# Feature-first layouts built by 32×32 VectorE transposes and a DRAM round trip instead of TensorE transposes, with the main loop rescheduled around the new latency

A Trainium2 kernel in Tile, reviewed for correctness before it was run.

## The reference

~~~python
import numpy as np
import jax
import jax.numpy as jnp
def _softmax(x, axis=-1):
    return jax.nn.softmax(x, axis=axis)
def _gelu(x):
    return jax.nn.gelu(x, approximate=True)
def _silu(x):
    return jax.nn.silu(x)
def _sigmoid(x):
    return jax.nn.sigmoid(x)
def _layernorm(x, axis=-1, eps=1e-05):
    m = jnp.mean(x, axis=axis, keepdims=True)
    v = jnp.var(x, axis=axis, keepdims=True)
    return (x - m) / jnp.sqrt(v + eps)
def _scatter_add(tgt, idx, src, axis=0):
    return tgt.at[idx].add(src)
def _segment_sum(src, seg, n):
    return jax.ops.segment_sum(src, seg, n)
kernel_name = 'mk_seq_preln_d1_jaxref_r2_288565'
def setup_inputs(seed: int=0):
    np.random.seed(seed)
    _w = jnp.asarray
    def _L0_attn_setup():
        import jax, jax.numpy as jnp
        import numpy as np
        D_MODEL = 512
        N_HEADS = 16
        D_HEAD = D_MODEL // N_HEADS
        EPS = 1e-05
        def _forward(x, ln_g, ln_b, W_qkv, b_qkv, W_gate, b_gate, W_proj, b_proj):
            B, T, D = x.shape
            H, d = (N_HEADS, D_HEAD)
            mu = jnp.mean(x, axis=-1, keepdims=True)
            var = jnp.mean((x - mu) ** 2, axis=-1, keepdims=True)
            x_norm = (x - mu) * jax.lax.rsqrt(var + EPS) * ln_g + ln_b
            qkv = x_norm @ W_qkv + b_qkv
            q, k, v = jnp.split(qkv, 3, axis=-1)
            gate = jax.nn.sigmoid(x @ W_gate + b_gate)
            gate = gate / (jnp.mean(gate, axis=-1, keepdims=True) + EPS)
            q = (q * gate).reshape(B, T, H, d)
            k = (k * gate).reshape(B, T, H, d)
            v = v.reshape(B, T, H, d)
            q = jax.nn.relu(q.astype(jnp.float32)) ** 2 + EPS
            k = jax.nn.relu(k.astype(jnp.float32)) ** 2 + EPS
            v = v.astype(jnp.float32)
            qT = jnp.transpose(q, (1, 0, 2, 3))
            kT = jnp.transpose(k, (1, 0, 2, 3))
            vT = jnp.transpose(v, (1, 0, 2, 3))
            def step(carry, inp):
                kv_s, k_s = carry
                q_t, k_t, v_t = inp
                kv_s = kv_s + k_t[..., :, None] * v_t[..., None, :]
                k_s = k_s + k_t
                num = jnp.einsum('bhd,bhdm->bhm', q_t, kv_s)
                den = jnp.einsum('bhd,bhd->bh', q_t, k_s)[..., None] + EPS
                return ((kv_s, k_s), num / den)
            init = (jnp.zeros((B, H, d, d), jnp.float32), jnp.zeros((B, H, d), jnp.float32))
            _, outT = jax.lax.scan(step, init, (qT, kT, vT))
            out = jnp.transpose(outT, (1, 0, 2, 3)).astype(x.dtype).reshape(B, T, D)
            return out @ W_proj + b_proj
        key = jax.random.key(seed)
        ks = jax.random.split(key, 7)
        B, T = (4, 1024)
        s = 1.0 / np.sqrt(D_MODEL)
        return {'x': jax.random.normal(ks[0], (B, T, D_MODEL), dtype=jnp.float32), 'ln_g': jnp.ones((D_MODEL,), jnp.float32), 'ln_b': jnp.zeros((D_MODEL,), jnp.float32), 'W_qkv': jax.random.normal(ks[1], (D_MODEL, 3 * D_MODEL), jnp.float32) * s, 'b_qkv': jnp.zeros((3 * D_MODEL,), jnp.float32), 'W_gate': jax.random.normal(ks[2], (D_MODEL, D_MODEL), jnp.float32) * s, 'b_gate': jnp.zeros((D_MODEL,), jnp.float32), 'W_proj': jax.random.normal(ks[3], (D_MODEL, D_MODEL), jnp.float32) * s, 'b_proj': jnp.zeros((D_MODEL,), jnp.float32)}
    _L0_attn_in = _L0_attn_setup()
    def _L0_ffn_setup():
        import jax, jax.numpy as jnp
        import numpy as np
        D_MODEL, D_FF, RANK = (512, 2048, 128)
        B, S = (4, 2048)
        key = jax.random.key(seed)
        ks = jax.random.split(key, 7)
        return {'x': jax.random.normal(ks[0], (B, S, D_MODEL), dtype=jnp.float32), 'U1': jax.random.normal(ks[1], (D_MODEL, RANK), dtype=jnp.float32) * 0.02, 'V1': jax.random.normal(ks[2], (RANK, D_FF), dtype=jnp.float32) * 0.02, 'b1': jnp.zeros((D_FF,), dtype=jnp.float32), 'U2': jax.random.normal(ks[3], (D_FF, RANK), dtype=jnp.float32) * 0.02, 'V2': jax.random.normal(ks[4], (RANK, D_MODEL), dtype=jnp.float32) * 0.02, 'b2': jnp.zeros((D_MODEL,), dtype=jnp.float32)}
    _L0_ffn_in = _L0_ffn_setup()
    _d = {'L0_attn_x': _L0_attn_in['x'], 'L0_attn_ln_g': _L0_attn_in['ln_g'], 'L0_attn_ln_b': _L0_attn_in['ln_b'], 'L0_attn_W_qkv': _L0_attn_in['W_qkv'], 'L0_attn_b_qkv': _L0_attn_in['b_qkv'], 'L0_attn_W_gate': _L0_attn_in['W_gate'], 'L0_attn_b_gate': _L0_attn_in['b_gate'], 'L0_attn_W_proj': _L0_attn_in['W_proj'], 'L0_attn_b_proj': _L0_attn_in['b_proj'], 'L0_ffn_U1': _L0_ffn_in['U1'], 'L0_ffn_V1': _L0_ffn_in['V1'], 'L0_ffn_b1': _L0_ffn_in['b1'], 'L0_ffn_U2': _L0_ffn_in['U2'], 'L0_ffn_V2': _L0_ffn_in['V2'], 'L0_ffn_b2': _L0_ffn_in['b2']}
    _x0 = _d['L0_attn_x']
    _d['L0_attn_x'] = jax.random.normal(jax.random.fold_in(jax.random.key(seed), 1), (4, 2048, 512), dtype=_x0.dtype)
    del _x0
    return _d
def reference(L0_attn_x, L0_attn_ln_g, L0_attn_ln_b, L0_attn_W_qkv, L0_attn_b_qkv, L0_attn_W_gate, L0_attn_b_gate, L0_attn_W_proj, L0_attn_b_proj, L0_ffn_U1, L0_ffn_V1, L0_ffn_b1, L0_ffn_U2, L0_ffn_V2, L0_ffn_b2):
    def _L0_attn_ref(x, ln_g, ln_b, W_qkv, b_qkv, W_gate, b_gate, W_proj, b_proj):
        import jax, jax.numpy as jnp
        import numpy as np
        D_MODEL = 512
        N_HEADS = 16
        D_HEAD = D_MODEL // N_HEADS
        EPS = 1e-05
        def _forward(x, ln_g, ln_b, W_qkv, b_qkv, W_gate, b_gate, W_proj, b_proj):
            B, T, D = x.shape
            H, d = (N_HEADS, D_HEAD)
            mu = jnp.mean(x, axis=-1, keepdims=True)
            var = jnp.mean((x - mu) ** 2, axis=-1, keepdims=True)
            x_norm = (x - mu) * jax.lax.rsqrt(var + EPS) * ln_g + ln_b
            qkv = x_norm @ W_qkv + b_qkv
            q, k, v = jnp.split(qkv, 3, axis=-1)
            gate = jax.nn.sigmoid(x @ W_gate + b_gate)
            gate = gate / (jnp.mean(gate, axis=-1, keepdims=True) + EPS)
            q = (q * gate).reshape(B, T, H, d)
            k = (k * gate).reshape(B, T, H, d)
            v = v.reshape(B, T, H, d)
            q = jax.nn.relu(q.astype(jnp.float32)) ** 2 + EPS
            k = jax.nn.relu(k.astype(jnp.float32)) ** 2 + EPS
            v = v.astype(jnp.float32)
            qT = jnp.transpose(q, (1, 0, 2, 3))
            kT = jnp.transpose(k, (1, 0, 2, 3))
            vT = jnp.transpose(v, (1, 0, 2, 3))
            def step(carry, inp):
                kv_s, k_s = carry
                q_t, k_t, v_t = inp
                kv_s = kv_s + k_t[..., :, None] * v_t[..., None, :]
                k_s = k_s + k_t
                num = jnp.einsum('bhd,bhdm->bhm', q_t, kv_s)
                den = jnp.einsum('bhd,bhd->bh', q_t, k_s)[..., None] + EPS
                return ((kv_s, k_s), num / den)
            init = (jnp.zeros((B, H, d, d), jnp.float32), jnp.zeros((B, H, d), jnp.float32))
            _, outT = jax.lax.scan(step, init, (qT, kT, vT))
            out = jnp.transpose(outT, (1, 0, 2, 3)).astype(x.dtype).reshape(B, T, D)
            return out @ W_proj + b_proj
        return _forward(x, ln_g, ln_b, W_qkv, b_qkv, W_gate, b_gate, W_proj, b_proj)
    def _L0_ffn_ref(x, U1, V1, b1, U2, V2, b2):
        import jax, jax.numpy as jnp
        import numpy as np
        D_MODEL, D_FF, RANK = (512, 2048, 128)
        B, S = (4, 2048)
        P = jnp.einsum('bsd,dr->bsr', x, U1)
        H = jax.nn.gelu(jnp.einsum('bsr,rf->bsf', P, V1) + b1)
        Q = jnp.einsum('bsf,fr->bsr', H, U2)
        return jnp.einsum('bsr,rd->bsd', Q, V2) + b2
    x = L0_attn_x
    x = x + _L0_attn_ref(_layernorm(x, axis=-1), L0_attn_ln_g, L0_attn_ln_b, L0_attn_W_qkv, L0_attn_b_qkv, L0_attn_W_gate, L0_attn_b_gate, L0_attn_W_proj, L0_attn_b_proj)
    x = x + _L0_ffn_ref(_layernorm(x, axis=-1), L0_ffn_U1, L0_ffn_V1, L0_ffn_b1, L0_ffn_U2, L0_ffn_V2, L0_ffn_b2)
    return x
_drawn_inputs = setup_inputs
def setup_inputs(seed=0):
    import zlib
    import numpy as np
    out = dict(_drawn_inputs(seed))
    spreads = {'L0_attn_ln_g': (1.0, 0.2),
     'L0_attn_ln_b': (0.0, 0.1),
     'L0_attn_b_qkv': (0.0, 0.1),
     'L0_attn_b_gate': (0.0, 0.8),
     'L0_attn_b_proj': (0.0, 0.1),
     'L0_ffn_b1': (0.0, 0.8),
     'L0_ffn_b2': (0.0, 0.594)}
    factors = {'L0_ffn_U1': 5.451, 'L0_ffn_V1': 5.467, 'L0_ffn_U2': 3.935, 'L0_ffn_V2': 4.232}
    for name, (base, spread) in spreads.items():
        noise = np.random.default_rng([zlib.crc32(name.encode()), seed]).standard_normal(out[name].shape)
        drawn = base * np.exp(spread * noise) if base else spread * noise
        out[name] = jnp.asarray(drawn.astype(out[name].dtype))
    for name, factor in factors.items():
        out[name] = (out[name] * factor).astype(out[name].dtype)
    return out
~~~

## The kernel before

This version passed the check below.

~~~python
from contextlib import ExitStack
import concourse.bass as bass
import concourse.tile as tile
from concourse import mybir
from concourse._compat import with_exitstack
from concourse.masks import make_identity, make_upper_triangular
F32 = mybir.dt.float32
AF = mybir.ActivationFunctionType
ALU = mybir.AluOpType
AX = mybir.AxisListType
P = 128
EPS = 1e-5
@with_exitstack
def tile_linear_attention_block(
    ctx: ExitStack,
    tc: tile.TileContext,
    x: bass.AP,
    ln_g: bass.AP,
    ln_b: bass.AP,
    w_qkv: bass.AP,
    b_qkv: bass.AP,
    w_gate: bass.AP,
    b_gate: bass.AP,
    w_proj: bass.AP,
    b_proj: bass.AP,
    u1: bass.AP,
    v1: bass.AP,
    b1: bass.AP,
    u2: bass.AP,
    v2: bass.AP,
    b2: bass.AP,
    out: bass.AP,
):
    nc = tc.nc
    B, T, D = x.shape
    DH = 32
    H = D // DH
    NK = D // P
    HG = P // DH
    FF = v1.shape[1]
    NF = FF // P
    R = u1.shape[1]
    NJ = 4
    BT = NJ * P
    NC = B * T // P
    NBLK = NC // NJ
    SEQ = T // P
    assert D == 512 and R == P and T % BT == 0
    xf = x.flatten_outer_dims()
    of = out.flatten_outer_dims()
    const = ctx.enter_context(tc.tile_pool(name="const", bufs=1))
    xp = ctx.enter_context(tc.tile_pool(name="xp", bufs=16))
    work = ctx.enter_context(tc.tile_pool(name="work", bufs=1))
    psum = ctx.enter_context(tc.tile_pool(name="psum", bufs=1, space=bass.MemoryType.PSUM))
    def bank(name):
        return psum.tile([P, 512], F32, tag="bank", bufs=6, name=name)
    x_of = {}
    def load_x(c):
        t = xp.tile([P, D], F32, tag="x", name=f"x_{c}")
        nc.sync.dma_start(t, xf[bass.ts(c, P), :])
        x_of[c] = t
    def columns(src, n, name):
        t = const.tile([P, n], F32, tag=name, name=name)
        nc.scalar.dma_start(t, src.rearrange("(k p) -> p k", p=P))
        return t
    def weights(src, name, cols=1):
        k, n = src.shape[0] // P, src.shape[1]
        t = const.tile([P, k, n], F32, tag=name, name=name)
        step = max(1, k // 4)
        pieces = []
        for m in range(cols):
            at = slice(m * n // cols, (m + 1) * n // cols)
            for c in range(0, k, step):
                pieces.append(
                    lambda c=c, at=at: nc.sync.dma_start(
                        t[:, c : c + step, at],
                        src[c * P : (c + step) * P, at].rearrange("(k p) n -> p k n", p=P),
                    )
                )
        return t, pieces
    def load(pieces):
        for piece in pieces:
            piece()
    load_x(0)
    g_col = columns(ln_g, NK, "g_col")
    b_col = columns(ln_b, NK, "b_col")
    def row(src, tag, bufs, name):
        t = work.tile([1, D], F32, tag=tag, bufs=bufs, name=name)
        nc.scalar.dma_start(t, src.unsqueeze(0))
        return t
    bg_one = row(b_gate, "a", 4, "bg_one")
    bqkv_one = [row(b_qkv[bass.ts(n, D)], "a", 4, f"bqkv_one_{n}") for n in range(3)]
    bp_one = row(b_proj, "oT", 1, "bp_one")
    b2_one = row(b2, "pT", 1, "b2_one")
    b1_col = columns(b1, NF, "b1_col")
    wg, pieces = weights(w_gate, "wg")
    load(pieces)
    for c in range(1, NJ):
        load_x(c)
    wqkv, pieces = weights(w_qkv, "wqkv", cols=3)
    load(pieces)
    load_x(NJ)
    wp, pieces = weights(w_proj, "wp")
    load(pieces)
    for c in range(NJ + 1, NJ + 2):
        load_x(c)
    u1_sb, pieces = weights(u1, "u1_sb")
    load(pieces)
    v1_sb, pieces = weights(v1, "v1_sb")
    load(pieces)
    u2_sb, pieces = weights(u2, "u2_sb")
    load(pieces)
    v2_sb, pieces = weights(v2, "v2_sb")
    load(pieces)
    ident = const.tile([P, P], F32, tag="ident", name="ident")
    make_identity(nc, ident)
    causal = const.tile([P, P], F32, tag="causal", name="causal")
    make_upper_triangular(nc, causal, val=1.0, diag=True)
    own_head = const.tile([P, P], F32, tag="own_head", name="own_head")
    nc.gpsimd.memset(own_head, 0.0)
    for r in range(HG):
        nc.gpsimd.memset(own_head[r * DH : (r + 1) * DH, r * DH : (r + 1) * DH], 1.0)
    keep = const.tile([P, NK, P + 1], F32, tag="keep", name="keep")
    nc.gpsimd.memset(keep, 1.0)
    nc.gpsimd.memset(keep[:, :, 0:1], 0.0)
    eps_col = const.tile([P, 1], F32, tag="eps_col", name="eps_col")
    nc.gpsimd.memset(eps_col, EPS)
    def new_moments(name):
        return work.tile([P, NJ, nc.vector.BN_AGGR_DIM], F32, tag="mv", bufs=5, name=name)
    def moments(src, mv, j):
        st = work.tile([P, nc.vector.BN_STATS_DIM], F32, tag="st", bufs=4, name="st")
        nc.vector.bn_stats(st, src)
        nc.vector.bn_aggr(mv[:, j, :], st)
    def inverse_deviation(var, tag, name):
        n = var.shape[-1]
        sd = work.tile([P, NJ], F32, tag="sd", bufs=4, name=f"sd_{name}")
        nc.scalar.activation(sd[:, 0:n], var, AF.Sqrt, bias=eps_col)
        rs = work.tile([P, NJ], F32, tag=tag, bufs=5, name=f"{tag}_{name}")
        nc.vector.reciprocal(rs[:, 0:n], sd[:, 0:n])
        return rs[:, 0:n]
    def normalizer(mean, rs, name):
        n = rs.shape[-1]
        shift = work.tile([P, NJ], F32, tag="shift", bufs=6, name=f"shift_{name}")
        nc.vector.scalar_tensor_tensor(shift[:, 0:n], mean, -1.0, rs, ALU.mult, ALU.mult)
        return rs, shift
    def normalized(src, norm, j, name):
        t = work.tile([P, D], F32, tag="xn", bufs=6, name=name)
        rs, shift = norm
        nc.scalar.activation(
            t, src, AF.Identity, scale=rs[:, j : j + 1], bias=shift[:, j : j + 1]
        )
        return t
    def features_first(src, name):
        ps = bank(name)
        for k in range(NK):
            nc.tensor.transpose(ps[:, bass.ts(k, P)], src[:, bass.ts(k, P)], ident)
        return ps.rearrange("p (g t) -> p g t", t=P)
    first_norm = {}
    def first_norm_factors(chunks, mv):
        at = slice(chunks[0] % NJ, chunks[-1] % NJ + 1)
        name = str(chunks[0])
        rs = inverse_deviation(mv[:, at, 1], "rs_o", name)
        norm = normalizer(mv[:, at, 0], rs, f"o{name}")
        inner = work.tile([P, NJ], F32, tag="inner", bufs=2, name=f"inner_{name}")
        inner = inner[:, 0 : len(chunks)]
        nc.vector.tensor_tensor(inner, mv[:, at, 1], rs, ALU.mult)
        nc.vector.tensor_tensor(inner, inner, rs, ALU.mult)
        scale = inverse_deviation(inner, "scale", name)
        for n, c in enumerate(chunks):
            first_norm[c] = norm, n, scale[:, n : n + 1]
    xlT_of = {}
    def normalize_chunk(c):
        norm, n, _ = first_norm[c]
        xl = normalized(x_of[c], norm, n, f"xl_{c}")
        t = work.tile([P, NK, P], F32, tag="xlT", bufs=NJ, name=f"xlT_{c}")
        def transposes():
            nc.scalar.copy(t, features_first(xl, f"ps_xl_{c}"))
            xlT_of[c] = t
        return transposes
    def project(c, w, col, name):
        ps = bank(name)
        for k in range(NK):
            nc.tensor.matmul(
                ps,
                xlT_of[c][:, k, :],
                w[:, k, col : col + D],
                start=(k == 0),
                stop=(k == NK - 1),
            )
        return ps
    def temp(name):
        return work.tile([P, D], F32, tag="tmp", bufs=2, name=name)
    def gate_of(c):
        ps = project(c, wg, 0, f"ps_g_{c}")
        gate = work.tile([P, D], F32, tag="gate", bufs=NJ, name=f"gate_{c}")
        nc.vector.tensor_add(gate, ps, bg_row)
        total = work.tile([P, 1], F32, tag="total", bufs=NJ, name=f"total_{c}")
        nc.scalar.activation(gate, gate, AF.Sigmoid, accum_out=total)
        rg = work.tile([P, 1], F32, tag="rg", bufs=NJ, name=f"rg_{c}")
        return gate, total, rg
    def gate_factor(total, rg):
        nc.vector.tensor_scalar(rg, total, 1.0 / D, EPS, ALU.mult, ALU.add)
        nc.vector.reciprocal(rg, rg)
    def squares_of(c, n, gate, rg):
        ps = project(c, wqkv, n * D, f"ps_qk_{c}_{n}")
        t = temp(f"qk_{c}_{n}")
        nc.vector.scalar_tensor_tensor(
            t, ps, first_norm[c][2], bqkv_row[:, n * D : (n + 1) * D], ALU.mult, ALU.add
        )
        nc.vector.scalar_tensor_tensor(t, t, 0.0, gate, ALU.max, ALU.mult)
        sq = work.tile([P, D], F32, tag="qk"[n], bufs=2, name=f"{'qk'[n]}_{c}")
        nc.scalar.activation(sq, t, AF.Square, scale=rg)
        return sq
    def values_of(c):
        scale = first_norm[c][2]
        ps = project(c, wqkv, 2 * D, f"ps_v_{c}")
        v = work.tile([P, D], F32, tag="v", bufs=2, name=f"v_{c}")
        nc.vector.scalar_tensor_tensor(
            v, ps, scale, bqkv_row[:, 2 * D : 3 * D], ALU.mult, ALU.add
        )
        return v
    state = {"S": None, "sums": None, "bank": None}
    def transposed(c, q, k):
        qT = work.tile([P, NK, P], F32, tag="qT", bufs=2, name=f"qT_{c}")
        kT = work.tile([P, NK, P + 1], F32, tag="kT", bufs=2, name=f"kT_{c}")
        if c % SEQ == 0:
            nc.gpsimd.memset(kT[:, :, 0:1], 0.0)
        else:
            nc.gpsimd.tensor_copy(kT[:, :, 0:1], state["sums"][:, :, P : P + 1])
        nc.scalar.activation(
            kT[:, :, 1 : P + 1], features_first(k, f"ps_kT_{c}"), AF.Identity, bias=eps_col
        )
        nc.scalar.activation(qT, features_first(q, f"ps_qT_{c}"), AF.Identity, bias=eps_col)
        nc.gpsimd.tensor_scalar_add(k, k, EPS)
        sums = work.tile([P, NK, P + 1], F32, tag="sums", bufs=2, name=f"sums_{c}")
        flat = "p g t -> p (g t)"
        nc.vector.tensor_tensor_scan(
            sums.rearrange(flat),
            keep.rearrange(flat),
            kT.rearrange(flat),
            0.0,
            ALU.mult,
            ALU.add,
        )
        state["sums"] = sums
        qs = work.tile([P, NK, P], F32, tag="qsum", name=f"qsum_{c}")
        nc.gpsimd.tensor_mul(qs, qT, sums[:, :, 1 : P + 1])
        return qT, kT, qs
    def scores_of(c, qT, kT):
        ps = [bank(f"ps_a_{c}_{r}") for r in range(HG)]
        for g in range(NK):
            for r in range(HG):
                rows = slice(r * DH, (r + 1) * DH)
                nc.tensor.matmul(
                    ps[r][:, bass.ts(g, P)],
                    kT[rows, g, 1 : P + 1],
                    qT[rows, g, :],
                    start=True,
                    stop=True,
                )
        scores = []
        for r in range(HG):
            a = work.tile([P, NK, P], F32, tag="a", bufs=4, name=f"a_{c}_{r}")
            nc.vector.tensor_tensor(
                a,
                ps[r].rearrange("p (g t) -> p g t", t=P),
                causal.unsqueeze(1).to_broadcast([P, NK, P]),
                ALU.mult,
            )
            scores.append(a)
        return scores
    def inverse_denominators(c, qs):
        back = work.tile([P, H, DH], F32, tag="back", name=f"back_{c}")
        nc.vector.transpose(back.rearrange("p n d -> p (n d)"), qs.rearrange("p g t -> p (g t)"))
        den = work.tile([P, H], F32, tag="den", bufs=2, name=f"den_{c}")
        nc.vector.reduce_sum(den, back, axis=AX.X)
        nc.vector.tensor_scalar_add(den, den, EPS)
        nc.vector.reciprocal(den, den)
        inv = work.tile([P, NK, P], F32, tag="inv", bufs=2, name=f"inv_{c}")
        nc.vector.transpose(
            inv.rearrange("p g t -> p (g t)"), den.unsqueeze(2).to_broadcast([P, H, DH])
        )
        return inv
    def weighted(c, scores, qT, k, v, inv):
        S = state["S"]
        first = c % SEQ == 0
        num = bank(f"ps_n_{c}")
        if not first:
            for g in range(NK):
                nc.tensor.matmul(
                    num[:, bass.ts(g, P)],
                    S[:, g, :],
                    qT[:, g, :],
                    start=(g == 0),
                    stop=False,
                    skip_group_check=True,
                )
        for g in range(NK):
            for r in range(HG):
                h = g * HG + r
                nc.tensor.matmul(
                    num[r * DH : (r + 1) * DH, bass.ts(g, P)],
                    v[:, h * DH : (h + 1) * DH],
                    scores[r][:, g, :],
                    start=first and g == 0,
                    stop=True,
                    skip_group_check=True,
                )
        oT = work.tile([P, NK, P], F32, tag="oT", name=f"oT_{c}")
        nc.vector.tensor_tensor(oT, num.rearrange("p (g t) -> p g t", t=P), inv, ALU.mult)
        if c % SEQ != SEQ - 1:
            if first:
                state["bank"] = psum.tile([P, 512], F32, tag="S", name=f"ps_S_{c}")
            for g in range(NK):
                nc.tensor.matmul(
                    state["bank"][:, bass.ts(g, P)],
                    k[:, bass.ts(g, P)],
                    v[:, bass.ts(g, P)],
                    start=first and g == 0,
                    stop=True,
                    skip_group_check=True,
                )
            new = work.tile([P, NK, P], F32, tag="S", bufs=2, name=f"S_{c}")
            nc.vector.tensor_tensor(
                new,
                state["bank"].rearrange("p (g e) -> p g e", e=P),
                own_head.unsqueeze(1).to_broadcast([P, NK, P]),
                ALU.mult,
            )
            state["S"] = new
        return oT
    def project_out(c, oT, mv):
        ps = bank(f"ps_p_{c}")
        for g in range(NK):
            nc.tensor.matmul(ps, oT[:, g, :], wp[:, g, :], start=(g == 0), stop=(g == NK - 1))
        xt = x_of[c]
        nc.vector.tensor_add(xt, ps, xt)
        moments(xt, mv, c % NJ)
    def feed_forward(b, mv):
        rs = inverse_deviation(mv[:, :, 1], "rs_f", str(b))
        norm = normalizer(mv[:, :, 0], rs, f"f{b}")
        held = {"h": {}}
        x2 = []
        def normalize(j):
            xt = x_of[b * NJ + j]
            x2.append(normalized(xt, norm, j, f"x2_{b}_{j}"))
            nc.gpsimd.tensor_add(xt, xt, b2_row)
        x2T = [work.tile([P, BT], F32, tag=f"x2T{k}", name=f"x2T_{b}_{k}") for k in range(NK)]
        def turn(k):
            ps = bank(f"ps_x2_{b}_{k}")
            for j in range(NJ):
                nc.tensor.transpose(ps[:, bass.ts(j, P)], x2[j][:, bass.ts(k, P)], ident)
            nc.scalar.copy(x2T[k], ps)
        def down():
            ps = bank(f"ps_P_{b}")
            for k in range(NK):
                nc.tensor.matmul(ps, u1_sb[:, k, :], x2T[k], start=(k == 0), stop=(k == NK - 1))
            held["p"] = work.tile([P, BT], F32, tag="pT", name=f"pT_{b}")
            nc.vector.tensor_copy(held["p"], ps)
            held["q"] = psum.tile([P, BT], F32, tag="acc", name=f"ps_Q_{b}")
        def hidden(f):
            ps = bank(f"ps_h_{b}_{f}")
            nc.tensor.matmul(ps, v1_sb[:, 0, bass.ts(f, P)], held["p"], start=True, stop=True)
            h = work.tile([P, BT], F32, tag="h", bufs=3, name=f"h_{b}_{f}")
            nc.scalar.activation(h, ps, AF.Gelu_apprx_tanh, bias=b1_col[:, f : f + 1])
            held["h"][f] = h
        def gather(f):
            nc.tensor.matmul(
                held["q"], u2_sb[:, f, :], held["h"].pop(f), start=(f == 0), stop=(f == NF - 1)
            )
        def both(f):
            if f < NF:
                hidden(f)
            if f >= 2:
                gather(f - 2)
            if f == NF + 1:
                held["qs"] = work.tile([P, BT], F32, tag="qs", name=f"qs_{b}")
                nc.vector.tensor_copy(held["qs"], held["q"])
        def up(j):
            c = b * NJ + j
            ps = bank(f"ps_u_{c}")
            nc.tensor.matmul(ps, held["qs"][:, bass.ts(j, P)], v2_sb[:, 0, :], start=True, stop=True)
            xt = x_of.pop(c)
            nc.vector.tensor_add(xt, ps, xt)
            nc.sync.dma_start(of[bass.ts(c, P), :], xt)
        return [lambda j=j: normalize(j) for j in range(NJ)], (
            [lambda k=k: turn(k) for k in range(NK)]
            + [down]
            + [lambda f=f: both(f) for f in range(NF + 2)]
            + [lambda j=j: up(j) for j in range(NJ)]
        )
    rest = []
    def pump(n):
        for _ in range(min(n, len(rest))):
            rest.pop(0)()
    ones = const.tile([1, P], F32, tag="ones", name="ones")
    nc.gpsimd.memset(ones, 1.0)
    wide = work.tile([P, NK, P], F32, tag="qs", name="wide")
    nc.vector.tensor_copy(wide, b_col.unsqueeze(2).to_broadcast([P, NK, P]))
    bg_row = const.tile([P, D], F32, tag="bg_row", name="bg_row")
    bqkv_row = const.tile([P, 3 * D], F32, tag="bqkv_row", name="bqkv_row")
    bp_row = const.tile([P, D], F32, tag="bp_row", name="bp_row")
    b2_row = const.tile([P, D], F32, tag="b2_row", name="b2_row")
    def spread(to, one, name):
        ps = bank(name)
        nc.tensor.matmul(ps, ones, one, start=True, stop=True)
        nc.vector.tensor_copy(to, ps)
    def fold_norm(n):
        cols = slice(n * D, (n + 1) * D)
        ps = bank(f"ps_b_{n}")
        nc.tensor.matmul(ps, ones, bqkv_one[n], start=True, stop=False)
        for k in range(NK):
            nc.tensor.matmul(ps, wide[:, k, :], wqkv[:, k, cols], start=False, stop=(k == NK - 1))
        nc.vector.tensor_copy(bqkv_row[:, cols], ps)
        for k in range(NK):
            nc.vector.tensor_scalar_mul(wqkv[:, k, cols], wqkv[:, k, cols], g_col[:, k : k + 1])
    mv = new_moments("mv_0")
    gates = {}
    spread(bg_row, bg_one, "ps_bg")
    for c in range(NJ):
        moments(x_of[c], mv, c)
        first_norm_factors([c], mv)
        normalize_chunk(c)()
        gates[c] = gate_of(c)
    for c in range(NJ):
        gate_factor(*gates[c][1:])
    for n in range(3):
        fold_norm(n)
    spread(bp_row, bp_one, "ps_bp")
    spread(b2_row, b2_one, "ps_b2")
    mv_first = mv_second = None
    ready = None
    waiting = []
    for c in range(NC + 1):
        b, j = divmod(c, NJ)
        live = c < NC
        def spare():
            if waiting:
                waiting.pop(0)()
        if live:
            gate, total, rg = gates[c] if c in gates else gate_of(c)
        if ready is not None:
            q_, k_, v_, qT, kT, qs = ready
            scores = scores_of(c - 1, qT, kT)
            inv = inverse_denominators(c - 1, qs)
        if live:
            if c not in gates:
                gate_factor(total, rg)
            q = squares_of(c, 0, gate, rg)
        spare()
        pump(1)
        if ready is not None:
            oT = weighted(c - 1, scores, qT, k_, v_, inv)
        if live:
            k = squares_of(c, 1, gate, rg)
        else:
            pump(2)
        spare()
        if ready is not None:
            if (c - 1) % NJ == 0:
                mv_second = new_moments(f"mv2_{b}")
            nc.gpsimd.tensor_add(x_of[c - 1], x_of[c - 1], bp_row)
            project_out(c - 1, oT, mv_second)
        turn = None
        if live:
            v = values_of(c)
            spare()
            n = c + NJ
            if n < NC:
                if j == 0:
                    mv_first = new_moments(f"mv_{b + 1}")
                moments(x_of[n], mv_first, j)
                if j == NJ - 1:
                    first_norm_factors(range(n - j, n + 1), mv_first)
            if NJ <= c + 1 < NC:
                turn = normalize_chunk(c + 1)
            if c + 6 < NC:
                load_x(c + 6)
        if c > NJ and j == 1:
            rest += ahead
        pump(6)
        if live:
            if turn is not None:
                turn()
            qT, kT, qs = transposed(c, q, k)
            ready = q, k, v, qT, kT, qs
        if c >= NJ and j == 0:
            waiting, ahead = feed_forward(b - 1, mv_second)
            spare()
    while waiting:
        waiting.pop(0)()
    rest += ahead
    pump(len(rest))
_INS = [
    "L0_attn_x",
    "L0_attn_ln_g",
    "L0_attn_ln_b",
    "L0_attn_W_qkv",
    "L0_attn_b_qkv",
    "L0_attn_W_gate",
    "L0_attn_b_gate",
    "L0_attn_W_proj",
    "L0_attn_b_proj",
    "L0_ffn_U1",
    "L0_ffn_V1",
    "L0_ffn_b1",
    "L0_ffn_U2",
    "L0_ffn_V2",
    "L0_ffn_b2",
]
_OUTS = [((4, 2048, 512), "float32")]
def kernel(**inputs):
    import numpy as _np
    import concourse.bacc as _bacc
    import concourse.tile as _tile
    from concourse import mybir as _mybir
    from concourse.bass_utils import run_bass_kernel_spmd as _run
    nc = _bacc.Bacc("TRN2", target_bir_lowering=False, num_devices=1)
    arrays, args = {}, []
    for name in _INS:
        a = _np.ascontiguousarray(inputs[name])
        arrays[f"in_{name}_dram"] = a
        args.append(
            nc.dram_tensor(
                f"in_{name}_dram", a.shape, _mybir.dt.from_np(a.dtype), kind="ExternalInput"
            ).ap()
        )
    for i, (shape, dtype) in enumerate(_OUTS):
        dt = _mybir.dt.from_np(_np.dtype(dtype))
        args.append(nc.dram_tensor(f"out_{i}_dram", shape, dt, kind="ExternalOutput").ap())
    with _tile.TileContext(nc) as tc:
        tile_linear_attention_block(tc, *args)
    r = _run(nc, [arrays], core_ids=[0])
    got = tuple(r.results[0][f"out_{i}_dram"] for i in range(len(_OUTS)))
    return got[0]
~~~

## The change

The change takes the steady-state transposes of the normalized input, queries, keys and feed-forward input off TensorE, PSUM and the ScalarE evacuation. VectorE transposes each 32×32 block, one DMA writes the result to a DRAM tile, and four DMAs read it back with the partition blocks in feature order. The consumers read the new `[P, NQ, NK, DH]` or `[P, NQ, DH, NK]` layouts through strided views. Normalization, moments and the feed-forward pieces move to other points of the loop so that the round trip is hidden, and the buffer counts are rebalanced to fit.

~~~diff
--- before.py
+++ after.py
@@ -48,11 +48,12 @@
     assert D == 512 and R == P and T % BT == 0
     xf = x.flatten_outer_dims()
     of = out.flatten_outer_dims()
     const = ctx.enter_context(tc.tile_pool(name="const", bufs=1))
-    xp = ctx.enter_context(tc.tile_pool(name="xp", bufs=16))
+    xp = ctx.enter_context(tc.tile_pool(name="xp", bufs=17))
     work = ctx.enter_context(tc.tile_pool(name="work", bufs=1))
     psum = ctx.enter_context(tc.tile_pool(name="psum", bufs=1, space=bass.MemoryType.PSUM))
+    dram = ctx.enter_context(tc.tile_pool(name="dram", bufs=1, space=bass.MemoryType.DRAM))
     def bank(name):
         return psum.tile([P, 512], F32, tag="bank", bufs=6, name=name)
     x_of = {}
     def load_x(c):
@@ -143,9 +144,9 @@
         shift = work.tile([P, NJ], F32, tag="shift", bufs=6, name=f"shift_{name}")
         nc.vector.scalar_tensor_tensor(shift[:, 0:n], mean, -1.0, rs, ALU.mult, ALU.mult)
         return rs, shift
     def normalized(src, norm, j, name):
-        t = work.tile([P, D], F32, tag="xn", bufs=6, name=name)
+        t = work.tile([P, D], F32, tag="xn", bufs=2, name=name)
         rs, shift = norm
         nc.scalar.activation(
             t, src, AF.Identity, scale=rs[:, j : j + 1], bias=shift[:, j : j + 1]
         )
@@ -154,8 +155,22 @@
         ps = bank(name)
         for k in range(NK):
             nc.tensor.transpose(ps[:, bass.ts(k, P)], src[:, bass.ts(k, P)], ident)
         return ps.rearrange("p (g t) -> p g t", t=P)
+    NQ = P // DH
+    def turned(src, to, name, order="k t"):
+        st = work.tile([P, NQ, P], F32, tag="blocks", bufs=3, name=f"blocks_{name}")
+        nc.vector.transpose(
+            st.rearrange(f"p j ({order}) -> p k j t", t=DH),
+            src.rearrange("p (k j m) -> p k j m", k=NK, m=DH),
+        )
+        dr = dram.tile([P, NQ, P], F32, tag="dr", bufs=6, name=f"dr_{name}")
+        nc.sync.dma_start(dr, st)
+        for i in range(NQ):
+            nc.sync.dma_start(
+                to[:, i].rearrange("p a b -> p (a b)"),
+                dr[i * DH : (i + 1) * DH].rearrange("m j f -> j m f"),
+            )
     first_norm = {}
     def first_norm_factors(chunks, mv):
         at = slice(chunks[0] % NJ, chunks[-1] % NJ + 1)
         name = str(chunks[0])
@@ -171,19 +186,23 @@
     xlT_of = {}
     def normalize_chunk(c):
         norm, n, _ = first_norm[c]
         xl = normalized(x_of[c], norm, n, f"xl_{c}")
-        t = work.tile([P, NK, P], F32, tag="xlT", bufs=NJ, name=f"xlT_{c}")
-        def transposes():
-            nc.scalar.copy(t, features_first(xl, f"ps_xl_{c}"))
-            xlT_of[c] = t
-        return transposes
+        t = work.tile([P, NQ, DH, NK], F32, tag="xlT", bufs=NJ, name=f"xlT_{c}")
+        xlT_of[c] = t
+        if c < NJ:
+            ps = features_first(xl, f"ps_xl_{c}")
+            nc.scalar.copy(
+                t.rearrange("p i t k -> p k (i t)"), ps
+            )
+        else:
+            turned(xl, t, f"xl_{c}", "t k")
     def project(c, w, col, name):
         ps = bank(name)
         for k in range(NK):
             nc.tensor.matmul(
                 ps,
-                xlT_of[c][:, k, :],
+                xlT_of[c][:, :, :, k].rearrange("p i t -> p (i t)"),
                 w[:, k, col : col + D],
                 start=(k == 0),
                 stop=(k == NK - 1),
             )
@@ -219,20 +238,30 @@
             v, ps, scale, bqkv_row[:, 2 * D : 3 * D], ALU.mult, ALU.add
         )
         return v
     state = {"S": None, "sums": None, "bank": None}
-    def transposed(c, q, k):
-        qT = work.tile([P, NK, P], F32, tag="qT", bufs=2, name=f"qT_{c}")
+    def turn_queries(c, q):
+        nc.scalar.activation(q, q, AF.Identity, bias=eps_col)
+        qT = work.tile([P, NQ, NK, DH], F32, tag="qT", bufs=2, name=f"qT_{c}")
+        turned(q, qT, f"q_{c}")
+        return qT
+    def turn_keys(c, k):
+        t = work.tile([P, NQ, NK, DH], F32, tag="kq", name=f"kq_{c}")
+        turned(k, t, f"k_{c}")
+        nc.gpsimd.tensor_scalar_add(k, k, EPS)
+        return t
+    def sums_of(c, kq, qT):
         kT = work.tile([P, NK, P + 1], F32, tag="kT", bufs=2, name=f"kT_{c}")
         if c % SEQ == 0:
             nc.gpsimd.memset(kT[:, :, 0:1], 0.0)
         else:
             nc.gpsimd.tensor_copy(kT[:, :, 0:1], state["sums"][:, :, P : P + 1])
         nc.scalar.activation(
-            kT[:, :, 1 : P + 1], features_first(k, f"ps_kT_{c}"), AF.Identity, bias=eps_col
-        )
-        nc.scalar.activation(qT, features_first(q, f"ps_qT_{c}"), AF.Identity, bias=eps_col)
-        nc.gpsimd.tensor_scalar_add(k, k, EPS)
+            kT[:, :, 1 : P + 1].rearrange("p k (i t) -> p k i t", t=DH),
+            kq.rearrange("p i k t -> p k i t"),
+            AF.Identity,
+            bias=eps_col,
+        )
         sums = work.tile([P, NK, P + 1], F32, tag="sums", bufs=2, name=f"sums_{c}")
         flat = "p g t -> p (g t)"
         nc.vector.tensor_tensor_scan(
             sums.rearrange(flat),
@@ -243,19 +272,23 @@
             ALU.add,
         )
         state["sums"] = sums
         qs = work.tile([P, NK, P], F32, tag="qsum", name=f"qsum_{c}")
-        nc.gpsimd.tensor_mul(qs, qT, sums[:, :, 1 : P + 1])
-        return qT, kT, qs
+        nc.gpsimd.tensor_mul(
+            qs.rearrange("p k (i t) -> p k i t", t=DH),
+            qT.rearrange("p i k t -> p k i t"),
+            sums[:, :, 1 : P + 1].rearrange("p k (i t) -> p k i t", t=DH),
+        )
+        return kT, qs
     def scores_of(c, qT, kT):
         ps = [bank(f"ps_a_{c}_{r}") for r in range(HG)]
         for g in range(NK):
             for r in range(HG):
                 rows = slice(r * DH, (r + 1) * DH)
                 nc.tensor.matmul(
                     ps[r][:, bass.ts(g, P)],
                     kT[rows, g, 1 : P + 1],
-                    qT[rows, g, :],
+                    qT[rows, :, g, :],
                     start=True,
                     stop=True,
                 )
         scores = []
@@ -289,9 +322,9 @@
             for g in range(NK):
                 nc.tensor.matmul(
                     num[:, bass.ts(g, P)],
                     S[:, g, :],
-                    qT[:, g, :],
+                    qT[:, :, g, :],
                     start=(g == 0),
                     stop=False,
                     skip_group_check=True,
                 )
@@ -339,23 +372,24 @@
     def feed_forward(b, mv):
         rs = inverse_deviation(mv[:, :, 1], "rs_f", str(b))
         norm = normalizer(mv[:, :, 0], rs, f"f{b}")
         held = {"h": {}}
-        x2 = []
+        x2T = work.tile([P, NJ, NQ, NK, DH], F32, tag="x2T", name=f"x2T_{b}")
         def normalize(j):
             xt = x_of[b * NJ + j]
-            x2.append(normalized(xt, norm, j, f"x2_{b}_{j}"))
+            x2 = normalized(xt, norm, j, f"x2_{b}_{j}")
             nc.gpsimd.tensor_add(xt, xt, b2_row)
-        x2T = [work.tile([P, BT], F32, tag=f"x2T{k}", name=f"x2T_{b}_{k}") for k in range(NK)]
-        def turn(k):
-            ps = bank(f"ps_x2_{b}_{k}")
-            for j in range(NJ):
-                nc.tensor.transpose(ps[:, bass.ts(j, P)], x2[j][:, bass.ts(k, P)], ident)
-            nc.scalar.copy(x2T[k], ps)
+            turned(x2, x2T[:, j], f"x2_{b}_{j}")
         def down():
             ps = bank(f"ps_P_{b}")
             for k in range(NK):
-                nc.tensor.matmul(ps, u1_sb[:, k, :], x2T[k], start=(k == 0), stop=(k == NK - 1))
+                nc.tensor.matmul(
+                    ps,
+                    u1_sb[:, k, :],
+                    x2T[:, :, :, k, :].rearrange("p j i t -> p (j i) t"),
+                    start=(k == 0),
+                    stop=(k == NK - 1),
+                )
             held["p"] = work.tile([P, BT], F32, tag="pT", name=f"pT_{b}")
             nc.vector.tensor_copy(held["p"], ps)
             held["q"] = psum.tile([P, BT], F32, tag="acc", name=f"ps_Q_{b}")
         def hidden(f):
@@ -383,10 +417,9 @@
             xt = x_of.pop(c)
             nc.vector.tensor_add(xt, ps, xt)
             nc.sync.dma_start(of[bass.ts(c, P), :], xt)
         return [lambda j=j: normalize(j) for j in range(NJ)], (
-            [lambda k=k: turn(k) for k in range(NK)]
-            + [down]
+            [down]
             + [lambda f=f: both(f) for f in range(NF + 2)]
             + [lambda j=j: up(j) for j in range(NJ)]
         )
     rest = []
@@ -419,17 +452,19 @@
     spread(bg_row, bg_one, "ps_bg")
     for c in range(NJ):
         moments(x_of[c], mv, c)
         first_norm_factors([c], mv)
-        normalize_chunk(c)()
+        normalize_chunk(c)
         gates[c] = gate_of(c)
+    mv_first = new_moments("mv_1")
+    moments(x_of[NJ], mv_first, 0)
     for c in range(NJ):
         gate_factor(*gates[c][1:])
     for n in range(3):
         fold_norm(n)
     spread(bp_row, bp_one, "ps_bp")
     spread(b2_row, b2_one, "ps_b2")
-    mv_first = mv_second = None
+    mv_second = None
     ready = None
     waiting = []
     for c in range(NC + 1):
         b, j = divmod(c, NJ)
@@ -438,52 +473,52 @@
             if waiting:
                 waiting.pop(0)()
         if live:
             gate, total, rg = gates[c] if c in gates else gate_of(c)
+            if NJ <= c + 1 < NC:
+                normalize_chunk(c + 1)
         if ready is not None:
             q_, k_, v_, qT, kT, qs = ready
             scores = scores_of(c - 1, qT, kT)
             inv = inverse_denominators(c - 1, qs)
         if live:
             if c not in gates:
                 gate_factor(total, rg)
             q = squares_of(c, 0, gate, rg)
-        spare()
+        if c > NJ and j == 2:
+            rest += ahead
         pump(1)
         if ready is not None:
             oT = weighted(c - 1, scores, qT, k_, v_, inv)
         if live:
+            qT = turn_queries(c, q)
             k = squares_of(c, 1, gate, rg)
+            spare()
         else:
             pump(2)
-        spare()
         if ready is not None:
             if (c - 1) % NJ == 0:
                 mv_second = new_moments(f"mv2_{b}")
             nc.gpsimd.tensor_add(x_of[c - 1], x_of[c - 1], bp_row)
             project_out(c - 1, oT, mv_second)
-        turn = None
         if live:
+            kq = turn_keys(c, k)
+            spare()
             v = values_of(c)
-            spare()
-            n = c + NJ
+            n = c + NJ + 1
             if n < NC:
-                if j == 0:
-                    mv_first = new_moments(f"mv_{b + 1}")
-                moments(x_of[n], mv_first, j)
-                if j == NJ - 1:
-                    first_norm_factors(range(n - j, n + 1), mv_first)
-            if NJ <= c + 1 < NC:
-                turn = normalize_chunk(c + 1)
+                if n % NJ == 0:
+                    mv_first = new_moments(f"mv_{n // NJ}")
+                moments(x_of[n], mv_first, n % NJ)
+                if n % NJ == NJ - 1:
+                    first_norm_factors(range(n + 1 - NJ, n + 1), mv_first)
             if c + 6 < NC:
                 load_x(c + 6)
-        if c > NJ and j == 1:
-            rest += ahead
-        pump(6)
+        pump(3)
+        spare()
+        pump(2)
         if live:
-            if turn is not None:
-                turn()
-            qT, kT, qs = transposed(c, q, k)
+            kT, qs = sums_of(c, kq, qT)
             ready = q, k, v, qT, kT, qs
         if c >= NJ and j == 0:
             waiting, ahead = feed_forward(b - 1, mv_second)
             spare()
~~~

## The check

The check is the build for the chip, then a run in the instruction-level simulator with its race detector on. The run must end, and the outputs must be finite and agree with the reference within bounds. The ways it can end:

A. it passes
B. a data race: two accesses to the same memory (SBUF, PSUM or DRAM) that nothing orders, a PSUM bank conflict among them
C. a semaphore race: a wait that different increments can meet, or an increment or clear that is not ordered with a wait and can change what the wait sees
D. deadlock or hang: instructions wait on each other for ever, whether the build finds the cycle, the simulator stops, or the run times out
E. NaN or inf turns up in an output or on the way
F. wrong values: finite, but they differ from the reference by more than the check allows
G. a read of memory that was never written or still holds another tile's data, or an access out of bounds
H. the build refuses the kernel: no space, an operand or instruction that the hardware rules do not allow, or a check of the builder such as low-precision accumulation
I. the chip stops the program with an error

## The review, before the run

**Layout of `turned`.** Block (k, j) of `src` holds columns k·128+j·32+m. After the transpose, `st[i*32+m, j, (k,t)] = src[i*32+t, k*128+j*32+m]`. The read-back takes `dr[i*DH:(i+1)*DH].rearrange("m j f -> j m f")` into `to[:, i]`. Partition j·32+m therefore receives feature k·128+p of token i·32+t, as wanted. With order `"t k"` the same holds for xlT. Its view `xlT_of[c][:, :, :, k]` has strides 128 and 4, and 128 = 32·4, so `(i t)` merges. For `x2T`, strides 512 and 128 merge as `(j i)`. `qT[rows, :, g, :]` gives tokens in order. The prologue branch writes the same xlT layout from PSUM.

**The DMA shapes.** The read-back pairs a `[128,128]` SBUF destination with a `[4,32,128]` DRAM source. The element order agrees and the run is 512 B. The block shuffle sits on the DRAM side, which the Trainium skill's DMA page recommends, since SBUF partitions come from dim 0 alone. If the builder rejected unequal shapes, or split the destination's partition dim, this line would fail. It is the least trusted place.

**DRAM tile.** One DMA writes all of `dr` and four DMAs read it. Being on the same queue does not order them, but `dr` is a pool tile, so Tile places semaphore waits for RAW. No byte is read before it is written.

**SBUF space.** With 32-byte padding, const is 78,016 B per partition and xp is 17·2048 = 34,816. Work is 44 tiles of 2048, plus 8,320 for kT and sums, plus about 1,536 of small tiles, which makes 99,968. The sum is 212,800. The skill's SBUF page leaves about 208 KiB = 212,992. It fits, but by under 200 B. Against the earlier version, xn gives back 4 tiles while blocks, kq and xp take 5.

**Slots and deadlock.** The test is whether every accessor of the old tile precedes the new tile's first write in code order.
- xlT (4): chunk c+1 is written in trip c, and xlT_{c-3} was last read in trip c-3.
- xn (2), blocks (3): consumed by the next instruction.
- kq (1): written and read in the same trip.
- qT (2): qT_c is written after `weighted(c-1)`, and its slot's old tile finished in trip c-1.
- x2T (1): block b starts at the end of trip 4b+4, and `down` of block b-1 ran in trip 4b+2.
- xp (17): x_m is stored in trip 4b+9, and its slot is reloaded in trip m+11 ≥ 4b+11.
- acc, qs, h, S: each old tile is finished before reuse.

Code order is thus a valid schedule.

**Loop counts.** Feed-forward work is 1+18+4 = 23 items, pumped six per trip from trip 4b+6. That gives 6+6+6+5, empty before the next `rest += ahead`. The four `normalize` calls run at the end of trip 4b+4 and at the three `spare()` calls of trip 4b+5, all before `down`. The tail loop drains block 15.

**Moments shifted by one.** `n = c + NJ + 1`, with index 0 of mv_1 filled in the prologue. Factors for chunks 4–7 exist after trip 2, and `normalize_chunk(4)` runs in trip 3. x_5 is loaded in the prologue and x_{c+6} in trip c, so each load precedes its use.

**Shadowing.** `qT` is rebound by `turn_queries` only after `weighted(c-1, scores, qT, ...)`.

**Numerics.** q receives EPS before its transpose. kT receives it through `bias=eps_col`. k receives it after VectorE has read it, a tracked WAR. Values match the old path.

**Operand ranks.** The transposes, the kT activation and the GpSimd multiply have three free dims at most. The matmul moving operands `[32,4,32]` and `[128,16,32]` match their 2-D outputs in count.

**PSUM.** Six bank tiles, S and acc make eight banks. Accumulation flags are unchanged.

A 0.68, B 0.04, C 0.02, D 0.05, E 0.01, F 0.05, G 0.03, H 0.11, I 0.01

Forecast: A.

## The result

The version passed the check. It also gave the right result on a Trainium2 chip.

## An earlier try

An earlier version of this change read memory that it had not written, or went out of bounds:

~~~text
RuntimeError: Attempt to read data for sbuf tensor x2T_0_1009 (id: 221) accessed memory that's partially uninitialized
~~~

From that version to this one:

~~~diff
--- before.py
+++ after.py
@@ -103,7 +103,7 @@
     load_x(NJ)
     wp, pieces = weights(w_proj, "wp")
     load(pieces)
-    for c in range(NJ + 1, NJ + 3):
+    for c in range(NJ + 1, NJ + 2):
         load_x(c)
     u1_sb, pieces = weights(u1, "u1_sb")
     load(pieces)
@@ -484,12 +484,15 @@
             if c not in gates:
                 gate_factor(total, rg)
             q = squares_of(c, 0, gate, rg)
+        if c > NJ and j == 2:
+            rest += ahead
         pump(1)
         if ready is not None:
             oT = weighted(c - 1, scores, qT, k_, v_, inv)
         if live:
             qT = turn_queries(c, q)
             k = squares_of(c, 1, gate, rg)
+            spare()
         else:
             pump(2)
         if ready is not None:
@@ -499,6 +502,7 @@
             project_out(c - 1, oT, mv_second)
         if live:
             kq = turn_keys(c, k)
+            spare()
             v = values_of(c)
             n = c + NJ + 1
             if n < NC:
@@ -507,10 +511,8 @@
                 moments(x_of[n], mv_first, n % NJ)
                 if n % NJ == NJ - 1:
                     first_norm_factors(range(n + 1 - NJ, n + 1), mv_first)
-            if c + 7 < NC:
-                load_x(c + 7)
-        if c > NJ and j == 1:
-            rest += ahead
+            if c + 6 < NC:
+                load_x(c + 6)
         pump(3)
         spare()
         pump(2)
~~~

## Which parts matter

Each of these was run through the same check:

- the change without its part at lines 293 to 357 (from `qT[:, g, :],`) of the kernel before: was refused by the build ("  line 565, in kernel: with _tile.TileContext(nc) as tc:")

## Why

**Filling x2T before `down` reads it.** This is the place an earlier try decides. `x2T` is one tile per block, written a quarter at a time by `turned(x2, x2T[:, j], f"x2_{b}_{j}")` and read whole by `down`. Tile orders a read only after writes that stand earlier in code, so `down` must come after all four `normalize` calls.

In the earlier try, `feed_forward` at the end of trip 4 was followed by one `spare()`, which ran normalize(0). Trip 5 then met `if c > NJ and j == 1:` and `rest += ahead` before `pump(3)`, whose first item is `down`. The only `spare()` of that trip came after it. One quarter of four was written, and the simulator reported `x2T_0_1009` as "partially uninitialized".

The new version adds two `spare()` calls, after `squares_of(c, 1, gate, rg)` and after `turn_keys(c, k)`, and moves `rest += ahead` to `j == 2`. Trip 5 now runs normalize(1), (2) and (3), and `down` is first pumped in trip 6. Blocks 0 to 14 follow this pattern. Block 15 is covered by `while waiting:` before the last `rest += ahead`.

**The single x2T slot.** Block b writes its first quarter at the end of trip 4b+4. The `down` of block b-1 ran in trip 4b+2, so the old reader precedes the new writer in code.

**The DRAM round trip.** One DMA fills `dr` and four read it back. Being issued from one queue would not order them, as the Trainium skill's DMA page says. The order comes from `dr` being a pool tile, for which Tile generates the waits. A raw DRAM buffer without waits would have been a race (not run).

**Layout.** `st` holds feature m of block (k, j) in partition i*32+m. The read-back `rearrange("m j f -> j m f")` puts it in partition j*32+m of `to[:, i]`, which is feature order. Each consumer must index the token block ahead of k. The old `qT[:, g, :]` on the new tile would still give 128 columns per partition, but it would pick token block g with all k: wrong values, not a shape error (not run alone).

**Old and new qT.** `turn_queries` rebinds `qT` only after `weighted(c - 1, scores, qT, k_, v_, inv)`. Moving it above that call would have multiplied the carried state by chunk c's queries and added the product to chunk c-1's weighted scores (not run).

**EPS.** q gets it before the transpose, kT through `bias=eps_col`, and k after `turned(k, t, ...)` has read it. Adding it to k first would have counted EPS twice in kT (not run).

**Shifted moments.** `n = c + NJ + 1` gives the factors of chunks 4 to 7 in trip 2. `normalize_chunk(4)` runs in trip 3.

**x slots.** At `load_x(c + 6)` in trip 4b+9, chunks 4b to 4b+15 are live. That is 16 of 17.

**The run with a part left out.** Lines 293 to 357 were put back, but the list that no longer calls `turn` stayed changed. `down` then reads x2T tiles that nothing writes, which probably explains the refusal. The printed line names only the `with` statement, so the cause is not settled. The run shows that these edits belong together, and little more.

**Not settled.** The pass shows that the build accepted the SBUF total and the DMA shapes. It does not confirm the review's byte count, and no run shows whether 17, 3 or 6 buffers are needed.

## On a chip

The version also gave the right result on a Trainium2 chip, so nothing is known to differ there. The skill's DMA page says that a read can see stale data behind a write on the same queue unless it waits on the completion semaphore, so the round trip depends on Tile's waits on `dr`. How much one correct chip run says about other timings, and whether the change is faster, nothing shown settles.

## The review in hindsight

The forecast of A was right. The step that mattered most was the trip count: "The four `normalize` calls run at the end of trip 4b+4 and at the three `spare()` calls of trip 4b+5, all before `down`." The earlier try failed at exactly that point, with three quarters of x2T not yet written.

The review gave it one sentence and named the DMA shapes as the least trusted place. That was a fair guess about the builder, and the pass closed it.

One count is slightly off. The review says the queue is "empty before the next `rest += ahead`". For block 14 the pumps take 6 in trip 62, 6 in trip 63, and 1+2+3+2 = 8 in trip 64. That is 20 of 23, so three `up` calls remain when the tail appends block 15. It does no harm, because `rest` is popped in order and those calls still run before block 15's items.

## What to carry to other kernels

When a tile is filled piecewise by work drawn from one queue and read by work drawn from another, count both queues trip by trip and check that the last piece is emitted before the first read. Tile supplies the waits for the order in which the code writes things; it does not move a write ahead of a read placed too early. After moving such calls, recount the first block, the steady state and the tail. For a round trip through DRAM, look for what makes the read wait on the write's completion, since sharing a queue does not.
